# Conditioned eight-expert MoE layer, gathered interaction layer, and gated feed-forward chain

A Trainium2 kernel in raw Bass, and a series of changes to it. Each change is traced through the code, then its result is given.

The tokens are cut into blocks of 512, and each compute engine runs its own stream of stages over the blocks: `A_stage` (conditioning and gating), `M` (the expert feed-forward), `C_stage` (normalisation and the gathered interaction tables) and `F_stage` (the closing feed-forward layers). `schedule` gives the Tensor, Scalar and Vector engines one common order, `M(i)` followed by a window that interleaves F of block i-1, A of block i+1 and C of block i, while the sync and Pool streams have their own loops. Most matmul operands are split into a high part written by the Scalar engine and a remainder written by the Vector engine, and the matmuls of `M` accumulate in PSUM banks `HB` and `OACC`. `G` and `Q` are three-slot rings shared by `M` and `F_stage`. Order between engines, and between dependent instructions of one engine, comes from counting semaphores and each engine's in-order queue; inside the block loops the targets are computed from the block number.

## The inputs

The reference program's inputs, by name, type and shape:

~~~text
x: float32 [128, 32, 128]
cond_512: float32 [128, 64]
itok_BxS_0_999: int32 [128, 32]
itok_BxS_0_4: int32 [128, 32]
cond_64: float32 [128, 64]
fside_Bx32_0: float32 [128, 32]
mask_BxS_ik0: int32 [128, 32]
L0_cond_W_dec: float32 [64, 3870]
L0_cond_b_dec: float32 [3870]
L0_cond_V: float32 [30, 128]
L0_ffn_Wg: float32 [8, 128]
L0_ffn_bg: float32 [8]
L0_ffn_W1: float32 [8, 256, 128]
L0_ffn_b1: float32 [8, 256]
L0_ffn_W2: float32 [8, 128, 256]
L0_ffn_b2: float32 [8, 128]
L1_cond_pw_g: float32 [125, 128]
L1_cond_pw_b: float32 [125, 128]
L1_cond_cp_g: float32 [5, 128]
L1_cond_cp_b: float32 [5, 128]
L1_cond_tm_g: float32 [5, 128]
L1_cond_tm_b: float32 [5, 128]
L1_cond_ms_g: float32 [3, 128]
L1_cond_ms_b: float32 [3, 128]
L1_cond_mem_W1: float32 [64, 128]
L1_cond_mem_b1: float32 [128]
L1_cond_mem_W2: float32 [128, 128]
L1_cond_mem_b2: float32 [128]
L1_cond_mem_g: float32 [128]
L1_cond_mem_be: float32 [128]
L1_cond_noi_W1: float32 [64, 128]
L1_cond_noi_b1: float32 [128]
L1_cond_noi_W2: float32 [128, 128]
L1_cond_noi_b2: float32 [128]
L1_cond_noi_g: float32 [128]
L1_cond_noi_be: float32 [128]
L1_cond_res_W1: float32 [32, 128]
L1_cond_res_b1: float32 [128]
L1_cond_res_W2: float32 [128, 128]
L1_cond_res_b2: float32 [128]
L1_cond_res_g: float32 [128]
L1_cond_res_be: float32 [128]
L1_cond_int_W1: float32 [768, 128]
L1_cond_int_b1: float32 [128]
L1_cond_int_W2: float32 [128, 128]
L1_cond_int_b2: float32 [128]
L1_cond_int_g: float32 [128]
L1_cond_int_be: float32 [128]
L1_cond_aw: float32 [6]
L1_ffn_w1_w: float32 [512, 128]
L1_ffn_w1_s: float32 [512]
L1_ffn_w2_w: float32 [512, 128]
L1_ffn_w2_s: float32 [512]
L1_ffn_h1_w: float32 [512, 512]
L1_ffn_h1_s: float32 [512]
L1_ffn_h2_w: float32 [512, 512]
L1_ffn_h2_s: float32 [512]
L1_ffn_w3_w: float32 [128, 512]
L1_ffn_w3_s: float32 [128]
~~~

## The kernel

This version passes the check below. Parts that the changes do not touch are left out, as marked.

~~~python
from contextlib import ExitStack
import concourse.bass as bass
from concourse import mybir
ALU = mybir.AluOpType
ACT = mybir.ActivationFunctionType
AX_X = mybir.AxisListType.X
F32 = mybir.dt.float32
F32R = mybir.dt.float32r
I32 = mybir.dt.int32
U32 = mybir.dt.uint32
P = 128
EPS = 1e-5
MASKED = -3.0e38
class Steps:
    def __init__(self, eng, sem, per_block, b):
        self.eng, self.sem, self.n, self.b, self.k = eng, sem, per_block, b, 0
    def __call__(self, ins):
        self.k += 1
        ins.then_inc(self.sem, 1)
        self.eng.wait_ge(self.sem, self.b * self.n + self.k)
    def end(self):
        assert self.k == self.n, (self.k, self.n)
def build(nc, A, out):
    B, D = A["cond_512T"].shape[1], P
    TOK = A["xT"].shape[1]
    S = TOK // B
    T = 512
    NB = TOK // T
    TT = T // P
    BB = T // S
    MU, KR = A["cond_512T"].shape[0], A["V"].shape[0]
    E = A["WgT"].shape[1]
    NH = A["W1T"].shape[1] // P
    HE = NH // E
    FC = A["w12T"].shape[1] // (2 * P)
    NP_, NC_, NM_ = A["pgb"].shape[0], A["ctg"].shape[0], A["msg"].shape[0]
    NI = NC_ + NM_
    RING = 3
    assert E == 8 and NI == 8 and NH % 4 == 0 and FC == 4
    with ExitStack() as ctx:
        def sb(name, shape, dt=F32, stack=ctx):
            return stack.enter_context(nc.sbuf_tensor(name, shape, dt))
        def sem(name):
            return ctx.enter_context(nc.semaphore(name))
        bank = [ctx.enter_context(nc.psum_tensor(f"bank{i}", [P, T], F32)) for i in range(8)]
        HB = bank[0:4]
        OACC = bank[4]
# ... lines 48 to 116 left out
        G = sb("G", [P, RING, T])
        Q = sb("Q", [P, RING, T])
# ... lines 119 to 143 left out
        gkx = sb("gkx", [P, 2, TT])
        gd = sb("gd", [P, TT])
        gth = sb("gth", [P, TT])
        gw2 = sb("gw2", [P, 2, TT])
        gw = sb("gw", [P, TT, E])
        ixb = sb("ixb", [P, 3, TT], I32)
        U_dram = nc.dram_tensor("U_scratch", [P, B * KR], F32, kind="Internal").ap()
        gw_dram = nc.dram_tensor("gw_scratch", [E, T], F32, kind="Internal").ap()
        ld_cond, ld_small, ld_state = sem("ld_cond"), sem("ld_small"), sem("ld_state")
        passed = sem("passed")
        ld_w = [sem(f"ld_w{i}") for i in range(6)]
        ones_row, u_mm, u_even, u_odd, u_stored, ident_r = (sem(n) for n in (
            "ones_row", "u_mm", "u_even", "u_odd", "u_stored", "ident_r"))
        w_hi, w_lo, small_src, small_hi, small_lo = (sem(n) for n in ("w_hi", "w_lo", "small_src", "small_hi", "small_lo"))
        aw_max, aw_exp, s_mm, sz_ready, s_th, sa_ready, sy_mm, sv_ready, srs_ready, sy_ready, syT_mm, syT_ready, wsc_ready, fold_mm, \
            ub_mm, dve_setup = (sem(n) for n in (
                "aw_max", "aw_exp", "s_mm", "sz_ready", "s_th", "sa_ready", "sy_mm", "sv_ready", "srs_ready", "sy_ready",
                "syT_mm", "syT_ready", "wsc_ready", "fold_mm", "ub_mm", "dve_setup"))
        x_in, u_in, t_mm, t_ready, cond_mm, cond_hi, cond_lo = (sem(n) for n in (
            "x_in", "u_in", "t_mm", "t_ready", "cond_mm", "cond_hi", "cond_lo"))
        gate_mm, gate_steps, gate_d, gate_th, gw_parts, gw_ready, gwT_mm, gwT_ready, gw_stored, gwb_in = (sem(n) for n in (
            "gate_mm", "gate_steps", "gate_d", "gate_th", "gw_parts", "gw_ready", "gwT_mm", "gwT_ready", "gw_stored", "gwb_in"))
        m_mm, m_gelu, m_mul, m_hi, m_lo, m_used, o_mm, x1_ready = (sem(n) for n in (
            "m_mm", "m_gelu", "m_mul", "m_hi", "m_lo", "m_used", "o_mm", "x1_ready"))
        x1_hi, x1_lo, xtok_mm, bn_steps, ve_ready, rstd_ready, xh_ready, ts_ready = (sem(n) for n in (
            "x1_hi", "x1_lo", "xtok_mm", "bn_steps", "ve_ready", "rstd_ready", "xh_ready", "ts_ready"))
        h_steps, h_ready, oh_ready, idx8_in, ixb_ready, gathered, kept = (sem(n) for n in (
            "h_steps", "h_ready", "oh_ready", "idx8_in", "ixb_ready", "gathered", "kept"))
        tr_mm, tr_hi, tr_lo, z_mm, z_th, a_ready, a_hi, a_lo, y_mm, yn_ready, yT_mm, f_full, f_hi, f_lo = (sem(n) for n in (
            "tr_mm", "tr_hi", "tr_lo", "z_mm", "z_th", "a_ready", "a_hi", "a_lo", "y_mm", "yn_ready", "yT_mm",
            "f_full", "f_hi", "f_lo"))
        n_mm, n_th, n_u, n_h, n_g, n_hi, n_lo, n_out, stored = (sem(n) for n in (
            "n_mm", "n_th", "n_u", "n_h", "n_g", "n_hi", "n_lo", "n_out", "stored"))
        NMM = 3 * FC + 1
        GATE_STEPS = 13
        NSET_W, NSMALL = 6, 6
        def settled(eng):
            eng.sem_inc(passed, 1)
        def flat(t):
            v = t[tuple(slice(None) for _ in t.shape)]
            return v if len(t.shape) == 2 else v.rearrange("p a b -> p (a b)")
        small_ops = [(wgf[:, :], (wg[0][:, :], wg[1][:, :])), (ib2f[:, :], (ib2[0][:, :], ib2[1][:, :])),
                     (wintf[:, :], (wint[0][:, :], wint[1][:, :])), (flat(wmixf), (flat(wmix[0]), flat(wmix[1]))),
                     (tab8f[:, :], (tab8[0][:, :], tab8[1][:, :])), (vecf[:, :], (vec[0][:, :], vec[1][:, :]))]
        block = ctx.enter_context(nc.Block())
        WINDOW = [("F", 0), ("A", 0), ("F", 1), ("C", 0), ("F", 2), ("A", 1), ("F", 3), ("A", 2),
                  ("F", 4), ("C", 1), ("F", 5), ("A", 3), ("F", 6), ("C", 2), ("F", 7), ("F", 8), ("C", 3),
                  ("F", 9), ("C", 4), ("F", 10), ("F", 11), ("C", 5), ("F", 12)]
        def window(stages, f=None, a=None, c=None):
            for kind, k in WINDOW:
                blk = {"F": f, "A": a, "C": c}[kind]
                if blk is not None:
                    stages[kind](blk, k)
        def schedule(eng, stages, M):
            window(stages, a=0)
            M(0)
            window(stages, a=1, c=0)
            M(1)
            window(stages, f=0, a=2, c=1)
            with eng.Fori(2, NB - 1) as i:
                M(i)
                window(stages, f=i - 1, a=i + 1, c=i)
            M(NB - 1)
            window(stages, f=NB - 2, c=NB - 1)
            window(stages, f=NB - 1)
        def first(b, n=1):
            return isinstance(b, int) and b < n
        @block.sync
        def _(sp):
            sp.dma_start(Wdec[0:MU, :], A["W_dec"]).then_inc(ld_cond, 16)
            sp.dma_start(Wdec[MU:MU + 1, :], A["b_dec"]).then_inc(ld_cond, 16)
            sp.dma_start(muT[0:MU, :], A["cond_512T"]).then_inc(ld_cond, 16)
            for dst, src in ((ident[:, :], "ident"), (Vw[:, :], "V"), (wgf[:, :], "WgT"), (b1c[:, :], "b1T"),
                             (b2e[32:40, :], "b2"), (iota8[:, :], "iota8"), (igb[:, :], "igb"),
                             (fsc[:, :], "fsc"), (ixp[:, :], "ixp"), (ixc[:, :], "ixc"), (ixm[:, :], "ixm"),
                             (ib2f[:, :], "int_b2"), (tbT[:, :, :], "tbT")):
# ... lines 220 to 233 left out
            for n, (src, width) in enumerate((("W1T", 2048), ("W2T", 2048), ("w12T", 1024), ("h1T", 2048),
# ... lines 235 to 237 left out
                sp.dma_start(stage[n % 2][:, 0:width], A[src]).then_inc(ld_w[n], 16)
            def load_x(b):
                if not first(b):
                    sp.wait_ge(x1_ready, b)
                sp.dma_start(xT[:, :], A["xT"][:, bass.ds(b * T, T)]).then_inc(x_in, 16)
                if not first(b):
                    sp.wait_ge(t_mm, b)
                sp.dma_start(Ub[:, :, :], U_dram[:, bass.ds(b * BB * KR, BB * KR)]).then_inc(u_in, 16)
            def load_idx(b):
                if not first(b):
                    sp.wait_ge(oh_ready, b)
                sp.dma_start(idx8[0:NC_, :], A["ic_row"][:, bass.ds(b * T, T)]
                             .partition_broadcast(NC_)).then_inc(idx8_in, 16)
                sp.dma_start(idx8[NC_:NI, :], A["im_row"][:, bass.ds(b * T, T)]
                             .partition_broadcast(NM_)).then_inc(idx8_in, 16)
            def spread_gw(b):
                sp.wait_ge(gwT_ready, b + 1)
                if not first(b):
                    sp.wait_ge(gwb_in, b * 16)
                    sp.wait_ge(m_mul, b * NH)
                sp.dma_start(gw_dram[:, :], rows[32:40, :]).then_inc(gw_stored, 16)
                sp.wait_ge(gw_stored, b * 16 + 16)
                sp.dma_start(gwb[:, :, :], gw_dram.partition_broadcast(P)).then_inc(gwb_in, 16)
            def store(b):
                sp.wait_ge(n_out, b + 1)
                sp.dma_start(out[:, bass.ds(b * T, T)], keep[:, :]).then_inc(stored, 16)
# ... lines 264 to 266 left out
            sp.wait_ge(u_stored, 16)
            load_x(0)
            load_idx(0)
            sp.wait_ge(w_lo, NSET_W)
            sp.wait_ge(small_lo, NSMALL)
            spread_gw(0)
            load_x(1)
            spread_gw(1)
            load_idx(1)
            load_x(2)
            spread_gw(2)
            load_idx(2)
            store(0)
            with sp.Fori(2, NB - 1) as i:
                load_x(i + 1)
                spread_gw(i + 1)
                load_idx(i + 1)
                store(i - 1)
            store(NB - 2)
            store(NB - 1)
            sp.wait_ge(stored, 16 * NB)
        @block.tensor
        def _(pe):
            pe.wait_ge(ld_cond, 48)
            pe.wait_ge(ones_row, 1)
            wd = Wdec[:, :].rearrange("m (i k) -> m i k", k=KR)
            for k in range(KR):
                if k >= 4:
                    pe.wait_ge(u_odd if k % 2 else u_even, k // 2 - 1)
                pe.matmul(HB[k % 4][:, 0:B], wd[:, 0:D, k], muT[:, :], start=True, stop=True).then_inc(u_mm, 1)
            pe.matmul(X0[0:KR, 0:B], wd[:, D, :], muT[:, :], start=True, stop=True).then_inc(ub_mm, 1)
# ... lines 298 to 318 left out
            def A_stage(b, k):
# ... lines 320 to 340 left out
                else:
                    pe.wait_ge(gw_ready, b + 1)
                    for t in range(TT):
                        mm = pe.transpose(X0[0:E, t * P:(t + 1) * P], gw[:, t, :], ident[:, :])
                    mm.then_inc(gwT_mm, 1)
            def M(b):
                lag = 3
                pe.wait_ge(gwT_ready, b + 1)
                pe.wait_ge(cond_lo, b + 1)
                pe.matmul(OACC[:, :], b2e[32:40, :], rows[32:40, :], start=True, stop=False)
                for c in range(NH + lag):
                    if c < NH:
                        if c >= 4:
                            pe.wait_ge(m_gelu, b * NH + c - 3)
                        elif not first(b, 2):
                            if c == 0:
                                pe.wait_ge(n_out, b - 1)
                            pe.wait_ge(n_g, (b - 1) * 2 * FC)
                        for n, (a, x_) in enumerate(((0, 0), (0, 1), (1, 0))):
                            mm = pe.matmul(HB[c % 4][:, :], W1[a][:, c * P:(c + 1) * P], condR[x_][:, :],
                                           start=(n == 0), stop=(n == 2))
                        mm.then_inc(m_mm, 1)
                    if c >= lag:
                        q = c - lag
                        pe.wait_ge(m_lo, b * NH + q + 1)
                        for n, (a, x_) in enumerate(((0, 0), (1, 0), (0, 1))):
                            mm = pe.matmul(OACC[:, :], W2[a][:, q, :], hB[x_][:, q % 4, :],
                                           start=False, stop=(q == NH - 1 and n == 2))
                        mm.then_inc(m_used, 1)
            def C_stage(b, k):
# ... lines 371 to 423 left out
            def F_stage(b, k):
                last = isinstance(b, int) and b == NB - 1
                if k < FC:
                    if k == 0:
                        pe.wait_ge(f_lo, b + 1)
                        if last:
                            pe.wait_ge(n_out, b)
                            pe.wait_ge(n_g, b * 2 * FC)
                        else:
                            pe.wait_ge(m_gelu, (b + 2) * NH)
                    elif k >= 2:
                        pe.wait_ge(n_h, b * FC + k - 1)
# ... lines 436 to 444 left out
                if layer == 1:
                    pe.wait_ge(n_h, b * FC + (3 if c < 2 else 4))
                elif layer == 2:
                    pe.wait_ge(n_g, b * 2 * FC + c + 1)
                else:
                    pe.wait_ge(n_g, b * 2 * FC + FC + 1)
                for kc in range(FC):
                    if c == 0:
                        pe.wait_ge(n_lo, b * 3 * FC + (layer - 1) * FC + kc + 1)
                    for n, (a, x_) in enumerate(((0, 0), (0, 1), (1, 0))):
                        mm = pe.matmul(HB[c][:, :], w[a][:, kc, c * P:(c + 1) * P], src[x_][:, kc, :],
# ... lines 456 to 459 left out
        def _(act):
# ... lines 461 to 467 left out
            def big_hi(n, dst):
                act.wait_ge(ld_w[n], 16)
                act.activation(dst, stage[n % 2][:, 0:dst.free_size()], ACT.Copy).then_inc(w_hi, 1)
# ... lines 471 to 482 left out
            def A_stage(b, k):
                if k == 1:
                    act.wait_ge(cond_mm, b + 1)
                    if not first(b):
                        act.wait_ge(m_mm, b * NH)
                    act.activation(condR[0][:, :], OACC[:, :], ACT.Copy).then_inc(cond_hi, 1)
                elif k == 2:
                    act.wait_ge(gate_d, b + 1)
                    act.activation(gth[:, :], gd[:, :], ACT.Tanh, scale=0.5).then_inc(gate_th, 1)
                elif k == 3:
                    act.wait_ge(gwT_mm, b + 1)
                    if not first(b):
                        act.wait_ge(gw_stored, b * 16)
                        act.wait_ge(m_mm, b * NH)
                    act.activation(rows[32:40, :], X0[0:E, :], ACT.Copy).then_inc(gwT_ready, 1)
            def M(b):
                def hi(c):
                    act.wait_ge(m_mul, b * NH + c + 1)
                    if c >= 4:
                        act.wait_ge(m_used, b * NH + c - 3)
                    elif not first(b, 2):
                        act.wait_ge(n_mm, (b - 1) * NMM)
                    act.activation(hB[0][:, c % 4, :], Q[:, c % RING, :], ACT.Copy).then_inc(m_hi, 1)
                if first(b):
                    act.wait_ge(w_lo, NSET_W)
                    act.wait_ge(small_lo, NSMALL)
                elif not first(b, 2):
                    act.wait_ge(n_lo, (b - 1) * 3 * FC)
                for c in range(NH):
                    act.wait_ge(m_mm, b * NH + c + 1)
                    if c >= RING:
                        act.wait_ge(m_mul, b * NH + c - RING + 1)
                    act.activation(G[:, c % RING, :], HB[c % 4][:, :], ACT.Gelu, bias=b1c[:, c:c + 1]).then_inc(m_gelu, 1)
                    if c >= 1:
                        hi(c - 1)
                hi(NH - 1)
            def C_stage(b, k):
                if k == 0:
                    act.wait_ge(x1_ready, b + 1)
                    if not first(b):
                        act.wait_ge(z_mm, b)
                    act.activation(cx[0][:, :], x1T[:, :], ACT.Copy).then_inc(x1_hi, 1)
# ... lines 525 to 530 left out
                elif k == 3:
# ... lines 532 to 534 left out
                    act.activation(ct[0][:, :], flat(ss), ACT.Copy).then_inc(a_hi, 1)
                elif k == 5:
                    act.wait_ge(f_full, b + 1)
                    act.activation(fin[0][:, :], flat(xh), ACT.Copy).then_inc(f_hi, 1)
            def F_stage(b, k):
                if k < FC:
                    def hi(c):
                        act.wait_ge(n_h, b * FC + c + 1)
                        act.activation(hA[0][:, c, :], Q[:, c % RING, :], ACT.Copy).then_inc(n_hi, 1)
                    act.wait_ge(n_mm, b * NMM + k + 1)
                    if k == 0 and not first(b):
                        act.wait_ge(n_lo, b * 3 * FC)
                    if k >= RING:
                        act.wait_ge(n_h, b * FC + k - RING + 1)
                    act.activation(G[:, k % RING, :], HB[2 * (k % 2)][:, :], ACT.Tanh, scale=hs1[:, k:k + 1]).then_inc(n_th, 1)
                    if k >= 1:
                        hi(k - 1)
                    if k == FC - 1:
                        hi(k)
                elif k < 3 * FC:
                    c = k % FC
                    dst = hB if k < 2 * FC else hA
                    act.wait_ge(n_mm, b * NMM + k + 1)
                    act.wait_ge(n_lo, b * 3 * FC + k - RING + 1)
                    act.activation(G[:, k % RING, :], HB[c][:, :], ACT.Gelu, scale=fsc[:, k + FC:k + FC + 1])\
                       .then_inc(n_g, 1)
                    act.wait_ge(n_g, b * 2 * FC + k - FC + 1)
                    act.activation(dst[0][:, c, :], G[:, k % RING, :], ACT.Copy).then_inc(n_hi, 1)
            schedule(act, {"A": A_stage, "C": C_stage, "F": F_stage}, M)
        @block.vector
        def _(dve):
# ... lines 566 to 580 left out
            for n in range(3):
                last = dve.tensor_scalar(sz[:, n * B:(n + 1) * B], X1[:, n * B:(n + 1) * B], sb1[:, n:n + 1], None, ALU.add)
            last.then_inc(sz_ready, 1)
            dve.wait_ge(aw_exp, 1)
            step(dve.reciprocal(awx[:, 3:4], awx[:, 2:3]))
            step(dve.tensor_scalar(aw_e[:, :], aw_e[:, :], awx[:, 3:4], None, ALU.mult))
            for n in range(6):
                last = dve.tensor_scalar(wsc[:, n, :], iW1[:, n, :], aw_e[:, n:n + 1], None, ALU.mult)
            last.then_inc(wsc_ready, 1)
            dve.wait_ge(s_th, 1)
            step(dve.scalar_tensor_tensor(out=sa[:, :], in0=sth[:, :], scalar=1.0, in1=sz[:, :], op0=ALU.add, op1=ALU.mult))
# ... lines 592 to 620 left out
            def big_lo(n, w):
                dve.wait_ge(w_hi, n + 1)
                dst = flat(w[1])
                dve.tensor_tensor(dst, stage[n % 2][:, 0:dst.free_size()], flat(w[0]).bitcast(F32), ALU.subtract)\
                   .then_inc(w_lo, 1)
            big_lo(0, W1)
            big_lo(1, W2)
            for n, (src, dst) in enumerate(small_ops):
                dve.wait_ge(small_hi, n + 1)
                dve.tensor_tensor(dst[1], src, dst[0].bitcast(F32), ALU.subtract).then_inc(small_lo, 1)
            for n, w in ((2, w12), (3, h1w), (4, h2w), (5, w3)):
                big_lo(n, w)
            def layer_norm(b, n, src, dst, step):
                for t in range(TT):
                    ins = dve.bn_stats(bn6[:, n, t, :], src(t))
                step(ins)
                settled(dve)
                for t in range(TT):
                    ins = dve.bn_aggr(mv[:, n, t, :], bn6[:, n, t, :])
                step(ins)
                dve.tensor_scalar(ve[:, n, :], mv[:, n, :, 1], EPS, None, ALU.add).then_inc(ve_ready, 1)
                dve.wait_ge(rstd_ready, b * 3 + n + 1)
                for t in range(TT):
                    ins = dve.tensor_scalar(dst[:, t, :], src(t), mv[:, n, t, 0:1], rstd[:, n, t:t + 1],
                                            ALU.subtract, ALU.mult)
                return ins
            def per_tile(v):
                return v.unsqueeze(2).broadcast_to([P, TT, E])
            def A_stage(b, k):
                if k == 0:
                    dve.wait_ge(t_mm, b + 1)
                    if not first(b):
                        dve.wait_ge(cond_mm, b)
                    dve.tensor_tensor(rows[0:KR, :].rearrange("k (b s) -> k b s", b=BB),
                                      X0[0:KR, :].rearrange("k (b s) -> k b s", b=BB),
                                      ub[:, bass.ds(b * BB, BB)].unsqueeze(2).broadcast_to([KR, BB, S]), ALU.add)\
                       .then_inc(t_ready, 1)
                elif k == 1:
                    dve.wait_ge(cond_hi, b + 1)
                    dve.tensor_tensor(condR[1][:, :], OACC[:, :], condR[0][:, :].bitcast(F32), ALU.subtract)\
                       .then_inc(cond_lo, 1)
                elif k == 2:
                    step = Steps(dve, gate_steps, GATE_STEPS, b)
                    dve.wait_ge(gate_mm, b + 1)
                    if not first(b):
                        dve.wait_ge(gw_ready, b)
                    step(dve.tensor_tensor(gt[:, :, :], X0[:, 0:TT * E].rearrange("p (t e) -> p t e", t=TT),
                                           bgt[:, :].unsqueeze(1).broadcast_to([P, TT, E]), ALU.add))
                    for r in range(2):
                        step(dve.reduce_max(gmx[:, r, :], gt[:, :, :], AX_X))
                        step(dve.tensor_tensor(gk[:, r, :, :], gt[:, :, :], per_tile(gmx[:, r, :]), ALU.is_equal))
                        step(dve.tensor_tensor(gk[:, r, :, :], gk[:, r, :, :],
                                               desc8[:, :].unsqueeze(1).broadcast_to([P, TT, E]), ALU.mult))
                        step(dve.reduce_max(gkx[:, r, :], gk[:, r, :, :], AX_X))
                        step(dve.tensor_tensor(g1[:, r, :, :], gk[:, r, :, :], per_tile(gkx[:, r, :]), ALU.is_equal))
# ... lines 676 to 685 left out
                    dve.wait_ge(gw_parts, b + 1)
                    if not first(b):
                        dve.wait_ge(gwT_mm, b)
                    dve.tensor_tensor(gw[:, :, :], g1[:, 0, :, :], g1[:, 1, :, :], ALU.add).then_inc(gw_ready, 1)
                    step.end()
            def M(b):
                def lo(c):
                    dve.wait_ge(m_hi, b * NH + c + 1)
                    dve.tensor_tensor(hB[1][:, c % 4, :], Q[:, c % RING, :], hB[0][:, c % 4, :].bitcast(F32), ALU.subtract)\
                       .then_inc(m_lo, 1)
                dve.wait_ge(gwb_in, b * 16 + 16)
                if not first(b, 2):
                    dve.wait_ge(n_lo, (b - 1) * 3 * FC)
                for c in range(NH):
                    dve.wait_ge(m_gelu, b * NH + c + 1)
                    if c >= RING:
                        dve.wait_ge(m_lo, b * NH + c - RING + 1)
                    dve.tensor_tensor(Q[:, c % RING, :], G[:, c % RING, :], gwb[:, c // HE, :], ALU.mult).then_inc(m_mul, 1)
                    if c >= 1:
                        lo(c - 1)
                lo(NH - 1)
                dve.wait_ge(m_used, b * NH + NH)
                dve.wait_ge(x_in, b * 16 + 16)
                if not first(b):
                    dve.wait_ge(kept, b)
                    dve.wait_ge(xtok_mm, b)
                dve.tensor_tensor(x1T[:, :], OACC[:, :], xT[:, :], ALU.add).then_inc(x1_ready, 1)
            def C_stage(b, k):
                if k == 0:
                    dve.wait_ge(x1_hi, b + 1)
                    dve.tensor_tensor(cx[1][:, :], x1T[:, :], cx[0][:, :].bitcast(F32), ALU.subtract).then_inc(x1_lo, 1)
                    step = Steps(dve, bn_steps, 6, b)
                    if not first(b):
                        dve.wait_ge(f_lo, b)
                    dve.wait_ge(xtok_mm, b + 1)
                    if not first(b):
                        dve.wait_ge(ts_ready, b * 2)
                        dve.wait_ge(f_hi, b)
                    layer_norm(b, 0, lambda t: X1[:, t * P:(t + 1) * P], xh, step).then_inc(xh_ready, 1)
                elif k == 1:
                    step = Steps(dve, h_steps, 3, b)
                    dve.wait_ge(xh_ready, b + 1)
                    dve.wait_ge(gathered, (b + 1) * 16 * 3 * TT)
                    if not first(b):
                        dve.wait_ge(yT_mm, b)
                    step(dve.tensor_tensor(hh[:, :, :], xh[:, :, :], gp[:, :, 0:P], ALU.mult))
# ... lines 732 to 750 left out
                elif k == 4:
# ... lines 752 to 755 left out
                    step.end()
                elif k == 5:
                    dve.wait_ge(yT_mm, b + 1)
                    dve.tensor_scalar(flat(xh), X1[:, :], igb[:, 0:1], igb[:, 1:2], ALU.mult, ALU.add).then_inc(f_full, 1)
                    dve.wait_ge(f_hi, b + 1)
                    dve.tensor_tensor(fin[1][:, :], flat(xh), fin[0][:, :].bitcast(F32), ALU.subtract).then_inc(f_lo, 1)
            def F_stage(b, k):
                if k < FC:
                    def lo(c):
                        dve.wait_ge(n_hi, b * 3 * FC + c + 1)
                        dve.tensor_tensor(hA[1][:, c, :], Q[:, c % RING, :], hA[0][:, c, :].bitcast(F32), ALU.subtract)\
                           .then_inc(n_lo, 1)
                    dve.wait_ge(n_th, b * FC + k + 1)
                    if k == 0:
                        last = isinstance(b, int) and b == NB - 1
                        dve.wait_ge(n_lo, b * 3 * FC) if last else dve.wait_ge(m_lo, (b + 2) * NH)
                    elif k >= RING:
                        dve.wait_ge(n_lo, b * 3 * FC + k - RING + 1)
                    dve.scalar_tensor_tensor(out=Q[:, k % RING, :], in0=G[:, k % RING, :], scalar=1.0,
                                             in1=HB[2 * (k % 2)][:, :], op0=ALU.add, op1=ALU.mult).then_inc(n_u, 1)
                    dve.wait_ge(n_u, b * FC + k + 1)
                    dve.scalar_tensor_tensor(out=Q[:, k % RING, :], in0=Q[:, k % RING, :], scalar=cs12[:, k:k + 1],
                                             in1=HB[2 * (k % 2) + 1][:, :], op0=ALU.mult, op1=ALU.mult).then_inc(n_h, 1)
                    if k >= 1:
                        lo(k - 1)
                    if k == FC - 1:
                        lo(k)
                elif k < 3 * FC:
                    c = k % FC
                    dst = hB if k < 2 * FC else hA
                    dve.wait_ge(n_hi, b * 3 * FC + k + 1)
                    dve.tensor_tensor(dst[1][:, c, :], G[:, k % RING, :], dst[0][:, c, :].bitcast(F32), ALU.subtract)\
                       .then_inc(n_lo, 1)
                else:
                    dve.wait_ge(n_mm, b * NMM + NMM)
                    dve.wait_ge(kept, b + 1)
                    dve.scalar_tensor_tensor(out=keep[:, :], in0=HB[0][:, :], scalar=fsc[:, 4 * FC:4 * FC + 1],
                                             in1=keep[:, :], op0=ALU.mult, op1=ALU.add).then_inc(n_out, 1)
            schedule(dve, {"A": A_stage, "C": C_stage, "F": F_stage}, M)
        @block.gpsimd
        def _(pool):
            def gather(b):
                settled(pool)
                for n, ix in enumerate((ixp, ixc, ixm)):
                    ins = pool.tensor_copy(ixb[:, n, :], ix[:, bass.ds(b * TT, TT)])
                ins.then_inc(ixb_ready, 1)
                pool.wait_ge(ixb_ready, b + 1)
                settled(pool)
                for t in range(TT):
                    for n, (dst, src) in enumerate(((gp, "pgb"), (gc, "ctg"), (gm, "msg"))):
                        pool.indirect_dma_start(out=dst[:, t, :], out_offset=None, in_=A[src],
                                                in_offset=bass.IndirectOffsetOnAxis(ap=ixb[:, n, t:t + 1].bitcast(U32), axis=0))\
                            .then_inc(gathered, 16)
            def pow_(b, n):
                pool.wait_ge(ve_ready, b * 3 + n + 1)
                pool.tensor_tensor(rstd[:, n, :], ve[:, n, :], mhalf[:, :], ALU.pow).then_inc(rstd_ready, 1)
            pool.wait_ge(sv_ready, 1)
            pool.tensor_tensor(srs[:, :], sve[:, :], mhalf[:, 0:3], ALU.pow).then_inc(srs_ready, 1)
            pool.wait_ge(ld_small, 16 * 15)
            gather(0)
            def C_stage(b, k):
                if k == 0:
                    pow_(b, 0)
                elif k == 1:
                    pool.wait_ge(gathered, (b + 1) * 16 * 3 * TT)
                    pool.wait_ge(xh_ready, b + 1)
                    if not first(b):
                        pool.wait_ge(a_lo, b)
                    pool.tensor_tensor(tt[:, :, :], xh[:, :, :], gc[:, :, P:2 * P], ALU.mult).then_inc(ts_ready, 1)
                    pow_(b, 1)
                    pool.tensor_tensor(ss[:, :, :], xh[:, :, :], gm[:, :, :], ALU.mult).then_inc(ts_ready, 1)
                elif k == 2:
                    if not (isinstance(b, int) and b == NB - 1):
                        pool.wait_ge(h_ready, b + 1)
                        pool.wait_ge(ts_ready, b * 2 + 2)
                        gather(b + 1)
                elif k == 4:
                    pow_(b, 2)
            def F_stage(b, k):
                pass
            def A_stage(b, k):
                pass
            def keep_x(b):
                if not first(b):
                    pool.wait_ge(stored, b * 16)
                pool.wait_ge(x1_ready, b + 1)
                settled(pool)
                pool.tensor_copy(keep[:, :], x1T[:, :]).then_inc(kept, 1)
            st = {"A": A_stage, "C": C_stage, "F": F_stage}
            window(st, c=0)
            keep_x(0)
            with pool.Fori(1, NB - 1) as i:
                window(st, c=i)
                keep_x(i)
            window(st, c=NB - 1)
            keep_x(NB - 1)
def kernel(**inputs):
    import numpy as np
    import concourse.bacc as bacc
    from concourse.bass_utils import run_bass_kernel_spmd as run
    g = {k: np.asarray(v) for k, v in inputs.items()}
    c1, f1, f0 = "L1_cond_", "L1_ffn_", "L0_ffn_"
    n = P
    def chunks(w):
        return w.reshape(-1, n, w.shape[1]).transpose(1, 0, 2).reshape(n, -1)
    def tiles(ix):
        return ix.reshape(-1, n).T
# ... lines 863 to 898 left out
    for name, a in lay.items():
        a = np.ascontiguousarray(a)
        arrays[name + "_in"] = a
        A[name] = nc.dram_tensor(name + "_in", a.shape, mybir.dt.from_np(a.dtype), kind="ExternalInput").ap()
    tok = lay["xT"].shape[1]
    out = nc.dram_tensor("outT", (n, tok), F32, kind="ExternalOutput").ap()
# ... lines 905 to 909 left out
~~~

## The check

Each version is built for the chip and then run in the instruction-level simulator with its race detector on. The run must end, and the outputs must be finite and agree with the reference within bounds. A version can fail by a data race (a PSUM bank conflict among them), a semaphore race, a deadlock, NaN or inf, wrong values, a read of memory that it has not written, or a refusal by the build. The simulator fills memory that was never written with NaN and refuses most reads of bytes that still belong to an earlier tile.

## Change 1, to the kernel above

~~~diff
--- before.py
+++ after.py
@@ -715,8 +715,6 @@
                     dve.wait_ge(x1_hi, b + 1)
                     dve.tensor_tensor(cx[1][:, :], x1T[:, :], cx[0][:, :].bitcast(F32), ALU.subtract).then_inc(x1_lo, 1)
                     step = Steps(dve, bn_steps, 6, b)
-                    if not first(b):
-                        dve.wait_ge(f_lo, b)
                     dve.wait_ge(xtok_mm, b + 1)
                     if not first(b):
                         dve.wait_ge(ts_ready, b * 2)
@@ -766,11 +764,6 @@
                         dve.tensor_tensor(hA[1][:, c, :], Q[:, c % RING, :], hA[0][:, c, :].bitcast(F32), ALU.subtract)\
                            .then_inc(n_lo, 1)
                     dve.wait_ge(n_th, b * FC + k + 1)
-                    if k == 0:
-                        last = isinstance(b, int) and b == NB - 1
-                        dve.wait_ge(n_lo, b * 3 * FC) if last else dve.wait_ge(m_lo, (b + 2) * NH)
-                    elif k >= RING:
-                        dve.wait_ge(n_lo, b * 3 * FC + k - RING + 1)
                     dve.scalar_tensor_tensor(out=Q[:, k % RING, :], in0=G[:, k % RING, :], scalar=1.0,
                                              in1=HB[2 * (k % 2)][:, :], op0=ALU.add, op1=ALU.mult).then_inc(n_u, 1)
                     dve.wait_ge(n_u, b * FC + k + 1)
~~~

The change removes the Vector engine's wait on `f_lo` in `C_stage` and its waits on `m_lo` and `n_lo` ahead of the first `Q` write in `F_stage` steps 0 and 3. Two things are to be checked: whether every read of a `Q` slot is over before `F_stage` overwrites that slot, and whether every read of the previous block's `xh` is over before `layer_norm` rewrites it.

`FC` is 4, `RING` is 3, and the 2048 columns of `W1T` make `NH` 16. For every block but the last, `F_stage` step 0 stands behind M of the next block, which waits after its last `lo` at `dve.wait_ge(m_used, b * NH + NH)`. The Tensor engine raises `m_used` behind `pe.wait_ge(m_lo, b * NH + q + 1)`, so all 16 `lo` reads are over, and each `lo` had awaited its `hi` through `m_hi`. In the last block `n_th` comes behind `act.wait_ge(n_lo, b * 3 * FC)`, all 12 of each earlier block. Step 3 rewrites slot 0: `lo(0)` is issued in step 1 after its `n_hi` wait, and step 2's `n_u` wait awaits a later Vector instruction. The Trainium skill (PSUM — Partial Sum Buffer) calls that queue strict FIFO, so this count covers `lo(0)`.

Of the previous block's `xh` readers, Pool's two products and the Scalar copy are still awaited by `dve.wait_ge(ts_ready, b * 2)` and `dve.wait_ge(f_hi, b)`. The Vector readers precede `M(b)`, whose `m_used` wait proves a later Vector instruction, `lo(15)`, complete. Both rewrites are ordered.

Verdict: it passes the check.

Result: the version passed the check.

## Change 2, on top of change 1

~~~diff
--- before.py
+++ after.py
@@ -150,7 +150,6 @@
         U_dram = nc.dram_tensor("U_scratch", [P, B * KR], F32, kind="Internal").ap()
         gw_dram = nc.dram_tensor("gw_scratch", [E, T], F32, kind="Internal").ap()
         ld_cond, ld_small, ld_state = sem("ld_cond"), sem("ld_small"), sem("ld_state")
-        passed = sem("passed")
         ld_w = [sem(f"ld_w{i}") for i in range(6)]
         ones_row, u_mm, u_even, u_odd, u_stored, ident_r = (sem(n) for n in (
             "ones_row", "u_mm", "u_even", "u_odd", "u_stored", "ident_r"))
@@ -178,7 +177,7 @@
         GATE_STEPS = 13
         NSET_W, NSMALL = 6, 6
         def settled(eng):
-            eng.sem_inc(passed, 1)
+            eng.wait_ge(ld_cond, 48)
         def flat(t):
             v = t[tuple(slice(None) for _ in t.shape)]
             return v if len(t.shape) == 2 else v.rearrange("p a b -> p (a b)")
@@ -198,16 +197,14 @@
             window(stages, a=0)
             M(0)
             window(stages, a=1, c=0)
-            M(1)
-            window(stages, f=0, a=2, c=1)
-            with eng.Fori(2, NB - 1) as i:
+            with eng.Fori(1, NB - 1) as i:
                 M(i)
                 window(stages, f=i - 1, a=i + 1, c=i)
             M(NB - 1)
             window(stages, f=NB - 2, c=NB - 1)
             window(stages, f=NB - 1)
-        def first(b, n=1):
-            return isinstance(b, int) and b < n
+        def first(b):
+            return isinstance(b, int) and b == 0
         @block.sync
         def _(sp):
             sp.dma_start(Wdec[0:MU, :], A["W_dec"]).then_inc(ld_cond, 16)
@@ -273,11 +270,7 @@
             load_x(1)
             spread_gw(1)
             load_idx(1)
-            load_x(2)
-            spread_gw(2)
-            load_idx(2)
-            store(0)
-            with sp.Fori(2, NB - 1) as i:
+            with sp.Fori(1, NB - 1) as i:
                 load_x(i + 1)
                 spread_gw(i + 1)
                 load_idx(i + 1)
@@ -352,7 +345,7 @@
                     if c < NH:
                         if c >= 4:
                             pe.wait_ge(m_gelu, b * NH + c - 3)
-                        elif not first(b, 2):
+                        elif not first(b):
                             if c == 0:
                                 pe.wait_ge(n_out, b - 1)
                             pe.wait_ge(n_g, (b - 1) * 2 * FC)
@@ -500,13 +493,13 @@
                     act.wait_ge(m_mul, b * NH + c + 1)
                     if c >= 4:
                         act.wait_ge(m_used, b * NH + c - 3)
-                    elif not first(b, 2):
+                    elif not first(b):
                         act.wait_ge(n_mm, (b - 1) * NMM)
                     act.activation(hB[0][:, c % 4, :], Q[:, c % RING, :], ACT.Copy).then_inc(m_hi, 1)
                 if first(b):
                     act.wait_ge(w_lo, NSET_W)
                     act.wait_ge(small_lo, NSMALL)
-                elif not first(b, 2):
+                else:
                     act.wait_ge(n_lo, (b - 1) * 3 * FC)
                 for c in range(NH):
                     act.wait_ge(m_mm, b * NH + c + 1)
@@ -542,7 +535,7 @@
                         act.wait_ge(n_h, b * FC + c + 1)
                         act.activation(hA[0][:, c, :], Q[:, c % RING, :], ACT.Copy).then_inc(n_hi, 1)
                     act.wait_ge(n_mm, b * NMM + k + 1)
-                    if k == 0 and not first(b):
+                    if k == 0:
                         act.wait_ge(n_lo, b * 3 * FC)
                     if k >= RING:
                         act.wait_ge(n_h, b * FC + k - RING + 1)
@@ -662,8 +655,6 @@
                 elif k == 2:
                     step = Steps(dve, gate_steps, GATE_STEPS, b)
                     dve.wait_ge(gate_mm, b + 1)
-                    if not first(b):
-                        dve.wait_ge(gw_ready, b)
                     step(dve.tensor_tensor(gt[:, :, :], X0[:, 0:TT * E].rearrange("p (t e) -> p t e", t=TT),
                                            bgt[:, :].unsqueeze(1).broadcast_to([P, TT, E]), ALU.add))
                     for r in range(2):
@@ -694,12 +685,8 @@
                     dve.tensor_tensor(hB[1][:, c % 4, :], Q[:, c % RING, :], hB[0][:, c % 4, :].bitcast(F32), ALU.subtract)\
                        .then_inc(m_lo, 1)
                 dve.wait_ge(gwb_in, b * 16 + 16)
-                if not first(b, 2):
-                    dve.wait_ge(n_lo, (b - 1) * 3 * FC)
                 for c in range(NH):
                     dve.wait_ge(m_gelu, b * NH + c + 1)
-                    if c >= RING:
-                        dve.wait_ge(m_lo, b * NH + c - RING + 1)
                     dve.tensor_tensor(Q[:, c % RING, :], G[:, c % RING, :], gwb[:, c // HE, :], ALU.mult).then_inc(m_mul, 1)
                     if c >= 1:
                         lo(c - 1)
~~~

The change makes `settled` a wait on `ld_cond`, starts the block loops at 1, narrows `first` to block 0, and removes the Vector engine's `gw_ready` wait and its `n_lo` and `m_lo` waits in `M`. Two things are to be checked: whether all reads of a `Q` slot precede its rewrite in `M`, and whether instructions after `settled` stay behind the waits before it.

In `M(0)` the Vector stream is: multiply 0, multiply 1, `lo(0)`, multiply 2, `lo(1)`, multiply 3. With `RING` 3, multiply 3 writes `Q` slot 0, which `lo(0)` reads. Its one wait is `m_gelu` at 4. Gelu 3 needs `m_mm` at 4 and `m_mul` at 1, and stands behind `hi(1)`, which waited for `m_mul` at 2. The Tensor engine issues the c = 3 matmuls before its first `m_lo` wait, at q = 0 of the same trip. `lo(1)` waited for `m_hi` at 2, again `m_mul` at 2. Everything known therefore ends at multiply 1, one instruction before `lo(0)`, so the write to `Q` has no proof that this read is over. On a chip the strict FIFO Vector queue, with two instructions between them, keeps the read first; it is the race detector's demand for a semaphore that is broken.

The second place is harmless. `ld_cond` reaches 48 from three DMAs of 16 at the head of the sync stream, and the waits ahead of `settled` remain in each stream.

The version fails with a data race on `Q`.

Verdict: it fails with a data race.

Result: the version failed with a data race.

~~~text
RaceCondition: Single-core race (core 0)
WRITE(Q) without proper synchronization with prior op READ(Q) which is DVE instruction #93, but this WRITE is only synchronized with DVE instructions through #92.
Prior Instruction I-2449 : DVE TensorTensor wait:S[m_hi]>=1 out=[dt.float32r@hB_l_set:[[2048, 128], [1, 512]]] in=[dt.float32@Q_set:[[1536, 128], [1, 512]], dt.float32@hB_h_set:[[2048, 128], [1, 512]]] op=AluOpType.subtract  update:S[m_lo]++1
Current Instruction I-2455 : DVE TensorTensor wait:S[m_gelu]>=4 out=[dt.float32@Q_set:[[1536, 128], [1, 512]]] in=[dt.float32@G_set:[[1536, 128], [1, 512]], dt.float32@gwb_set+512:[[4096, 128], [1, 512]]] op=AluOpType.mult  update:S[m_mul]++1
~~~

## Change 3, to the kernel above

~~~diff
--- before.py
+++ after.py
@@ -273,11 +273,7 @@
             load_x(1)
             spread_gw(1)
             load_idx(1)
-            load_x(2)
-            spread_gw(2)
-            load_idx(2)
-            store(0)
-            with sp.Fori(2, NB - 1) as i:
+            with sp.Fori(1, NB - 1) as i:
                 load_x(i + 1)
                 spread_gw(i + 1)
                 load_idx(i + 1)
@@ -352,7 +348,7 @@
                     if c < NH:
                         if c >= 4:
                             pe.wait_ge(m_gelu, b * NH + c - 3)
-                        elif not first(b, 2):
+                        elif not first(b):
                             if c == 0:
                                 pe.wait_ge(n_out, b - 1)
                             pe.wait_ge(n_g, (b - 1) * 2 * FC)
@@ -662,8 +658,6 @@
                 elif k == 2:
                     step = Steps(dve, gate_steps, GATE_STEPS, b)
                     dve.wait_ge(gate_mm, b + 1)
-                    if not first(b):
-                        dve.wait_ge(gw_ready, b)
                     step(dve.tensor_tensor(gt[:, :, :], X0[:, 0:TT * E].rearrange("p (t e) -> p t e", t=TT),
                                            bgt[:, :].unsqueeze(1).broadcast_to([P, TT, E]), ALU.add))
                     for r in range(2):
~~~

The change starts the sync engine's loop at block 1, issues the Tensor engine's `n_out` and `n_g` waits from `M(1)` on, and removes the Vector engine's `gw_ready` wait. Two things are to be checked: whether the previous block's `g1` has been read before the gate steps rewrite it, and whether the waits now issued in `M(1)` are legal and can be met.

The last reader of `g1` is the Vector add into `gw`, at the end of A stage k = 2. The next block's first rewrite is the sixth step: one add into `gt`, then for r = 0 `reduce_max`, `is_equal`, multiply, `reduce_max`, `is_equal`. `Steps` makes the Vector engine wait after each, so the rewrite follows `gate_steps` at `b * 13 + 5`. `step.end()` asserts 13 steps per block, so earlier blocks supply exactly `b * 13`, and the other five are this block's own instructions, issued after the old `gw` add. The Vector queue is strict FIFO; their completion includes that add, and `g1` has been read.

In `M(1)`, `first(1)` is false, so the Tensor engine now waits for `n_out` at `b - 1` = 0 and `n_g` at `(b - 1) * 2 * FC` = 0. Any count meets these, and `M(0)` skips the branch, so no target is negative. The sync loop's trip i = 1 issues `load_x(2)`, `spread_gw(2)`, `load_idx(2)`, `store(0)`, the four peeled calls in their order, with `first(2)` false either way. Nothing is reordered or blocked.

Verdict: it passes the check.

Result: the version passed the check.

## Change 4, to the kernel above

~~~diff
--- before.py
+++ after.py
@@ -542,7 +542,7 @@
                         act.wait_ge(n_h, b * FC + c + 1)
                         act.activation(hA[0][:, c, :], Q[:, c % RING, :], ACT.Copy).then_inc(n_hi, 1)
                     act.wait_ge(n_mm, b * NMM + k + 1)
-                    if k == 0 and not first(b):
+                    if k == 0:
                         act.wait_ge(n_lo, b * 3 * FC)
                     if k >= RING:
                         act.wait_ge(n_h, b * FC + k - RING + 1)
@@ -662,8 +662,6 @@
                 elif k == 2:
                     step = Steps(dve, gate_steps, GATE_STEPS, b)
                     dve.wait_ge(gate_mm, b + 1)
-                    if not first(b):
-                        dve.wait_ge(gw_ready, b)
                     step(dve.tensor_tensor(gt[:, :, :], X0[:, 0:TT * E].rearrange("p (t e) -> p t e", t=TT),
                                            bgt[:, :].unsqueeze(1).broadcast_to([P, TT, E]), ALU.add))
                     for r in range(2):
~~~

The change issues the Scalar engine's `n_lo` wait in `F_stage` for block 0 too, and removes the Vector engine's `gw_ready` wait ahead of the gate steps. Two things are to be checked: whether the `n_lo` wait for block 0 is legal and can be met, and whether the previous block's `g1` has been read before the gate steps rewrite it.

`window(stages, f=0, a=2, c=1)` passes block 0 to `F_stage` as a literal. There `act.wait_ge(n_lo, b * 3 * FC)` has the target 0 · 12 = 0, which a semaphore holding zero already satisfies. For block 1 the target is 12: four `lo` subtracts plus eight from steps 4 to 11 of block 0. The wait already existed for that block and is unchanged. The new wait is legal and holds up nothing.

The add into `gw` reads both halves of `g1` and is the Vector engine's last instruction of the gate stage. In the following block, the first write to `g1` is the sixth instruction given to `step`. Each `step` waits for `gate_steps` at `b * 13 + k`, and the assertion in `step.end()` fixes 13 increments per block. Meeting `b * 13 + 1` therefore takes a completed instruction of the new block, issued after the old add. In a strict FIFO Vector queue that completion covers the add, five steps before `g1` is rewritten. The removed `gw_ready` wait asked for a fact already established.

Verdict: it passes the check.

Result: the version passed the check.

## Change 5, to the kernel above

~~~diff
--- before.py
+++ after.py
@@ -198,16 +198,14 @@
             window(stages, a=0)
             M(0)
             window(stages, a=1, c=0)
-            M(1)
-            window(stages, f=0, a=2, c=1)
-            with eng.Fori(2, NB - 1) as i:
+            with eng.Fori(1, NB - 1) as i:
                 M(i)
                 window(stages, f=i - 1, a=i + 1, c=i)
             M(NB - 1)
             window(stages, f=NB - 2, c=NB - 1)
             window(stages, f=NB - 1)
-        def first(b, n=1):
-            return isinstance(b, int) and b < n
+        def first(b):
+            return isinstance(b, int) and b == 0
         @block.sync
         def _(sp):
             sp.dma_start(Wdec[0:MU, :], A["W_dec"]).then_inc(ld_cond, 16)
@@ -352,7 +350,7 @@
                     if c < NH:
                         if c >= 4:
                             pe.wait_ge(m_gelu, b * NH + c - 3)
-                        elif not first(b, 2):
+                        elif not first(b):
                             if c == 0:
                                 pe.wait_ge(n_out, b - 1)
                             pe.wait_ge(n_g, (b - 1) * 2 * FC)
@@ -500,13 +498,13 @@
                     act.wait_ge(m_mul, b * NH + c + 1)
                     if c >= 4:
                         act.wait_ge(m_used, b * NH + c - 3)
-                    elif not first(b, 2):
+                    elif not first(b):
                         act.wait_ge(n_mm, (b - 1) * NMM)
                     act.activation(hB[0][:, c % 4, :], Q[:, c % RING, :], ACT.Copy).then_inc(m_hi, 1)
                 if first(b):
                     act.wait_ge(w_lo, NSET_W)
                     act.wait_ge(small_lo, NSMALL)
-                elif not first(b, 2):
+                else:
                     act.wait_ge(n_lo, (b - 1) * 3 * FC)
                 for c in range(NH):
                     act.wait_ge(m_mm, b * NH + c + 1)
@@ -542,7 +540,7 @@
                         act.wait_ge(n_h, b * FC + c + 1)
                         act.activation(hA[0][:, c, :], Q[:, c % RING, :], ACT.Copy).then_inc(n_hi, 1)
                     act.wait_ge(n_mm, b * NMM + k + 1)
-                    if k == 0 and not first(b):
+                    if k == 0:
                         act.wait_ge(n_lo, b * 3 * FC)
                     if k >= RING:
                         act.wait_ge(n_h, b * FC + k - RING + 1)
@@ -694,7 +692,7 @@
                     dve.tensor_tensor(hB[1][:, c % 4, :], Q[:, c % RING, :], hB[0][:, c % 4, :].bitcast(F32), ALU.subtract)\
                        .then_inc(m_lo, 1)
                 dve.wait_ge(gwb_in, b * 16 + 16)
-                if not first(b, 2):
+                if not first(b):
                     dve.wait_ge(n_lo, (b - 1) * 3 * FC)
                 for c in range(NH):
                     dve.wait_ge(m_gelu, b * NH + c + 1)
~~~

The change starts the loop in `schedule` at block 1 instead of 2, and narrows `first` to block 0, so several waits in `M` and `F_stage` apply one block earlier. Two things are to be checked: whether the `n_out`, `n_g`, `n_mm` and `n_lo` targets can be met at `i` = 1, and whether the loop keeps every engine's stages in the order the peeled code gave.

With i = 1, `M` gets b = 1. The Tensor engine's targets are `b - 1` = 0 on `n_out` and `(b - 1) * 2 * FC` = 0 on `n_g`; the Scalar engine's are `(b - 1) * NMM` = 0 on `n_mm` and `(b - 1) * 3 * FC` = 0 on `n_lo`; the Vector engine's is 0 on `n_lo`. `F_stage` gets i - 1 = 0, so its Scalar wait on `n_lo` is `b * 3 * FC` = 0. All are met by empty counts. `M(0)` is still called with a literal, so `first` holds and no target of minus one block arises. At i = 2 the targets are 1, 8, 13 and 12, the formulas used already.

The peeled lines were `M(1)` and `window(stages, f=0, a=2, c=1)`. Trip i = 1 issues `M(i)` and `window(stages, f=i - 1, a=i + 1, c=i)`, which is f = 0, a = 2, c = 1 through the same `WINDOW` list. The bound `NB - 1` and the three tail calls are unchanged. Each engine using `schedule` therefore keeps its sequence.

Verdict: it passes the check.

Result: the version passed the check.

## Change 6, on top of change 5

~~~diff
--- before.py
+++ after.py
@@ -150,7 +150,6 @@
         U_dram = nc.dram_tensor("U_scratch", [P, B * KR], F32, kind="Internal").ap()
         gw_dram = nc.dram_tensor("gw_scratch", [E, T], F32, kind="Internal").ap()
         ld_cond, ld_small, ld_state = sem("ld_cond"), sem("ld_small"), sem("ld_state")
-        passed = sem("passed")
         ld_w = [sem(f"ld_w{i}") for i in range(6)]
         ones_row, u_mm, u_even, u_odd, u_stored, ident_r = (sem(n) for n in (
             "ones_row", "u_mm", "u_even", "u_odd", "u_stored", "ident_r"))
@@ -177,8 +176,6 @@
         NMM = 3 * FC + 1
         GATE_STEPS = 13
         NSET_W, NSMALL = 6, 6
-        def settled(eng):
-            eng.sem_inc(passed, 1)
         def flat(t):
             v = t[tuple(slice(None) for _ in t.shape)]
             return v if len(t.shape) == 2 else v.rearrange("p a b -> p (a b)")
@@ -271,11 +268,7 @@
             load_x(1)
             spread_gw(1)
             load_idx(1)
-            load_x(2)
-            spread_gw(2)
-            load_idx(2)
-            store(0)
-            with sp.Fori(2, NB - 1) as i:
+            with sp.Fori(1, NB - 1) as i:
                 load_x(i + 1)
                 spread_gw(i + 1)
                 load_idx(i + 1)
@@ -632,7 +625,6 @@
                 for t in range(TT):
                     ins = dve.bn_stats(bn6[:, n, t, :], src(t))
                 step(ins)
-                settled(dve)
                 for t in range(TT):
                     ins = dve.bn_aggr(mv[:, n, t, :], bn6[:, n, t, :])
                 step(ins)
@@ -713,8 +705,6 @@
                     dve.wait_ge(x1_hi, b + 1)
                     dve.tensor_tensor(cx[1][:, :], x1T[:, :], cx[0][:, :].bitcast(F32), ALU.subtract).then_inc(x1_lo, 1)
                     step = Steps(dve, bn_steps, 6, b)
-                    if not first(b):
-                        dve.wait_ge(f_lo, b)
                     dve.wait_ge(xtok_mm, b + 1)
                     if not first(b):
                         dve.wait_ge(ts_ready, b * 2)
@@ -764,11 +754,6 @@
                         dve.tensor_tensor(hA[1][:, c, :], Q[:, c % RING, :], hA[0][:, c, :].bitcast(F32), ALU.subtract)\
                            .then_inc(n_lo, 1)
                     dve.wait_ge(n_th, b * FC + k + 1)
-                    if k == 0:
-                        last = isinstance(b, int) and b == NB - 1
-                        dve.wait_ge(n_lo, b * 3 * FC) if last else dve.wait_ge(m_lo, (b + 2) * NH)
-                    elif k >= RING:
-                        dve.wait_ge(n_lo, b * 3 * FC + k - RING + 1)
                     dve.scalar_tensor_tensor(out=Q[:, k % RING, :], in0=G[:, k % RING, :], scalar=1.0,
                                              in1=HB[2 * (k % 2)][:, :], op0=ALU.add, op1=ALU.mult).then_inc(n_u, 1)
                     dve.wait_ge(n_u, b * FC + k + 1)
@@ -793,12 +778,10 @@
         @block.gpsimd
         def _(pool):
             def gather(b):
-                settled(pool)
                 for n, ix in enumerate((ixp, ixc, ixm)):
                     ins = pool.tensor_copy(ixb[:, n, :], ix[:, bass.ds(b * TT, TT)])
                 ins.then_inc(ixb_ready, 1)
                 pool.wait_ge(ixb_ready, b + 1)
-                settled(pool)
                 for t in range(TT):
                     for n, (dst, src) in enumerate(((gp, "pgb"), (gc, "ctg"), (gm, "msg"))):
                         pool.indirect_dma_start(out=dst[:, t, :], out_offset=None, in_=A[src],
@@ -837,7 +820,6 @@
                 if not first(b):
                     pool.wait_ge(stored, b * 16)
                 pool.wait_ge(x1_ready, b + 1)
-                settled(pool)
                 pool.tensor_copy(keep[:, :], x1T[:, :]).then_inc(kept, 1)
             st = {"A": A_stage, "C": C_stage, "F": F_stage}
             window(st, c=0)
~~~

The change deletes `settled` and `passed`, starts the sync engine's loop at block 1, and removes the Vector engine's `f_lo` wait and the waits ahead of `F_stage`'s `Q` writes. Two things are to be checked: whether all reads of a `Q` slot precede its rewrite in `F_stage`, and whether `bn_aggr`, the `ixb` and `keep` copies and the gathers stay ordered behind their producers.

`lo` and `hi` read `Q`. Before F of any block but the last, M of the next block waits after its last `lo` at `dve.wait_ge(m_used, b * NH + NH)`; `m_used` follows the Tensor engine's `m_lo` waits, and each `lo` followed `m_hi`, so M's reads are over. The last block's `n_th` follows `act.wait_ge(n_lo, b * 3 * FC)`, 12 per earlier block. Step 3 reuses slot 0; step 2's `n_u` wait awaits a Vector instruction issued after `lo(0)` on a FIFO queue, and `lo(0)` had awaited `n_hi`. The `m_used` wait of `M(b)` likewise proves `lo(15)`, issued after the Vector engine's reads of the previous block's `xh`, complete before `layer_norm` rewrites it.

`settled` only incremented a counter, while the waits stay. `step(ins)` awaits the fourth `bn_stats` ahead of `bn_aggr`. Pool awaits `gathered` at 192 per block in k = 1, so old `ixb` offsets are consumed before k = 2 copies new ones. The third copy raises `ixb_ready`; by the Trainium skill (GPSIMD Engine Reference) completion needs all eight cores, and each finishes its share of one instruction before the next, so all three copies precede the gathers. The `keep` copy follows `stored` and `x1_ready`. Sync trip 1 repeats its four peeled calls.

Verdict: it passes the check.

Result: the version passed the check.
